# A change to a kernel

A Trainium2 kernel in raw Bass. Each change is traced through the code before it is run; then its result is given, and at the end why.

## The inputs

From the reference program:

~~~python
kernel_name = 'mk_metaformer_d1_conv_nchw384_r2_16ce35'
~~~

The reference program's inputs, by name, type and shape:

~~~text
x: float32 [16, 192, 32, 32]
L0_conv_temperature: float32 [8, 1, 1]
L0_conv_qkv_w: float32 [576, 192]
L0_conv_qkv_b: float32 [576]
L0_conv_proj_w: float32 [192, 192]
L0_conv_proj_b: float32 [192]
L0_ffn_gate_w: float32 [192, 4]
L0_ffn_gate_b: float32 [4]
L0_ffn_w1: float32 [4, 192, 768]
L0_ffn_b1: float32 [4, 768]
L0_ffn_w2: float32 [4, 768, 192]
L0_ffn_b2: float32 [4, 192]
~~~

## The kernel

This version passes the check below. Parts that the changes do not touch are left out, as marked.

~~~python
from contextlib import ExitStack
import concourse.bass as bass
from concourse import mybir
F32 = mybir.dt.float32
F16 = mybir.dt.float16
I32 = mybir.dt.int32
ALU = mybir.AluOpType
ACT = mybir.ActivationFunctionType
AX = mybir.AxisListType
B, C, NTOK = 16, 192, 1024
NH, HD = 8, 24
P = 128
HC = C // 2
NT = NTOK // P
# ... lines 15 to 23 stand in the diff
UNITS = NH * NT
PRING = 8
QRING = 2
LN1_EPS, LN2_EPS, NORM_EPS = 1e-6, 1e-5, 1e-12
MAGIC = 1597463007.0
PRODUCTS = [(0, 0, P), (1, 1, P), (2, 2, P), (0, 3, P), (1, 4, 64)]
class Steps:
    def __init__(self, eng, sem, base=0):
        self.eng, self.sem, self.base, self.n = eng, sem, base, 0
    def mark(self, ins):
        ins.then_inc(self.sem, 1)
        self.n += 1
        return self.n
    def wait(self, n):
        self.eng.wait_ge(self.sem, self.base + n)
    def now(self, ins):
        self.wait(self.mark(ins))
# ... lines 41 to 49 left out
def mean_and_var(eng, steps, stats, mean, var, t, eps, done=None):
# ... lines 51 to 54 left out
    steps.mark(eng.tensor_scalar(t, t, 0.5, 0.0, ALU.mult, ALU.add))
    steps.now(eng.tensor_scalar(var, var, 1.0 / C, eps, ALU.mult, ALU.add))
    steps.now(eng.tensor_tensor(t, t, t, ALU.mult))
    last = eng.tensor_tensor(var, var, t, ALU.add)
    if done is None:
# ... lines 60 to 65 stand in the diff
        out += [(k, r - lag) for lag, k in enumerate("abc") if 0 <= r - lag < NT]
    return out
ROUND0, ROUND = 13, 5
POST_SLOTS = [(1, 3, 4), (1, 3, 4)] + [(3, 4)] * (NT - 1)
def unit_jobs():
    post = iter(post_order())
    jobs = {u: [("x", u)] for u in range(NT)}
    jobs.update({u: [next(post)] for u in range(NT, ROUND0 - 1)})
    jobs[ROUND0 - 1] = [("n", 0)]
    for r in range(NT + 2):
        u = ROUND0 + ROUND * r
        jobs.update({u + v: [] for v in range(ROUND)})
        if r < NT:
# ... lines 79 to 94 stand in the diff
    return not isinstance(img, int) or img + 1 < B
def has_post(img):
    return not isinstance(img, int) or img >= 1
def jobs_at(img, u):
# ... lines 99 to 111 stand in the diff
        return ctx.enter_context(nc.semaphore(name))
    x_img = x.rearrange("b (k c) h w -> b c k (h w)", k=2)
    x1_img = x1_tokens.rearrange("(b t p) c -> b p t c", p=P, t=NT)
    ident = sb("ident", [P, P])
    ident16 = sb("ident16", [P, P], F16)
    w_qkv = sb("w_qkv", [P, 5, QKV], F16)
    w_proj = sb("w_proj", [HC, 2, C])
    bias_qkv = sb("bias_qkv", [P, QKV])
# ... lines 120 to 127 stand in the diff
    var = sb("var", [P, NT])
    rstd = sb("rstd", [P, NT])
    tmp8 = sb("tmp8", [P, NT])
# ... lines 131 to 144 stand in the diff
    o_rec = sb("o_rec", [P, NH])
    o_t = sb("o_t", [HC, 2, 2, P])
    x1 = sb("x1", [P, NT, C])
    flat = probs[:, :, :].rearrange("p r n -> p (r n)")
    w_src = flat[0:HC, 0:6 * 2 * C].rearrange("p (j c) -> p j c", j=6)
    p_src = flat[0:HC, 2304:2304 + 2 * C].rearrange("p (j c) -> p j c", j=2)
    w_f32 = flat[:, 3072:3072 + 3 * QKV].rearrange("p (s n) -> p s n", s=3)
    ps_s = ctx.enter_context(nc.psum_tensor("ps_s", [P, 2, 2, HALF], F32))
    ps_o = ctx.enter_context(nc.psum_tensor("ps_o", [P, 2, HALF], F32))
    ps_m = ctx.enter_context(nc.psum_tensor("ps_m", [P, 2, HALF], F32))
    s_const = sem("s_const")
    s_zero = sem("s_zero")
    s_x1_free = sem("s_x1_free")
    s_wload = sem("s_wload")
    s_bload = sem("s_bload")
# ... lines 160 to 165 stand in the diff
            wv = qkv_w.rearrange("(j r) c -> r j c", r=HC)
# ... lines 167 to 175 stand in the diff
            pool.memset(ident16[:, :], 0.0).then_inc(s_zero, 1)
            pool.wait_ge(s_zero, 2)
            for m in (ident, ident16):
                pool.affine_select(out=m[:, :], in_=m[:, :], compare_op=ALU.not_equal, fill=1.0, base=0,
                                   pattern=[[-1, P]], channel_multiplier=1).then_inc(s_const, 1)
            own = Steps(pool, s_const, 2)
            own.now(pool.memset(v_aug[:, :, :, :, HD:HD + 1], 1.0))
            own.now(pool.memset(v_aug[:, :, :, :, HD + 1:32], 0.0))
            pool.memset(x1[:, 0, 0:1], 0.0).then_inc(s_x1_free, 16)
        @block.tensor
        def _(pe):
            pe.wait_ge(s_const, 1)
            pe.wait_ge(s_wload, 48)
            n = 0
            for s, lo in ((0, 0), (1, P), (2, 64)):
                for j in range(6):
                    if n >= 2:
                        pe.wait_ge(s_wt_free, n - 1)
                    pe.transpose(ps_m[:, n % 2, 0:HC], w_src[:, j, lo:lo + P], ident[0:HC, 0:HC]).then_inc(s_wt, 1)
                    n += 1
            for k in range(2):
                for j in range(2):
                    pe.wait_ge(s_wt_free, n - 1)
                    pe.transpose(ps_m[0:HC, n % 2, 0:HC], p_src[:, j, k * HC:(k + 1) * HC],
                                 ident[0:HC, 0:HC]).then_inc(s_wt, 1)
                    n += 1
        @block.vector
        def _(dve):
            st = Steps(dve, s_setup)
            n = 0
            for s in range(3):
                for j in range(6):
                    dve.wait_ge(s_wt, n + 1)
                    dve.tensor_scalar(w_f32[:, s, j * HC:(j + 1) * HC], ps_m[:, n % 2, 0:HC], WSCALE, None,
                                      ALU.mult).then_inc(s_wt_free, 1)
                    n += 1
            for k in range(2):
                for j in range(2):
                    dve.wait_ge(s_wt, n + 1)
                    dve.tensor_copy(w_proj[:, k, j * HC:(j + 1) * HC],
                                    ps_m[0:HC, n % 2, 0:HC]).then_inc(s_wt_free, 1)
                    n += 1
            dve.wait_ge(s_wt_free, n)
            st.now(dve.tensor_copy(w_qkv[:, 0:3, :], w_f32))
            st.now(dve.tensor_tensor(w_qkv[:, 3, :], w_f32[:, 0, :], w_qkv[:, 0, :], ALU.subtract))
            st.now(dve.tensor_tensor(w_qkv[0:64, 4, :], w_f32[0:64, 1, :], w_qkv[0:64, 1, :], ALU.subtract))
            dve.wait_ge(s_bload, 48)
            st.now(dve.memset(minus_half[:, :], -0.5))
            st.now(dve.tensor_scalar(shift[:, 0, :], temps[:, :], -1.0, None, ALU.mult))
# ... lines 225 to 231 stand in the diff
    s_xn = sem("s_xn")
    s_qk = sem("s_qk")
    s_scores = sem("s_scores")
    s_probs = sem("s_probs")
# ... lines 236 to 240 left out
    s_res = sem("s_res")
    s_sumsq = sem("s_sumsq")
    s_inv = sem("s_inv")
    s_post = sem("s_post")
    def wait_taken(eng, img, job):
# ... lines 246 to 259 stand in the diff
    def scores(pe, img, par, u):
        g, m, j = u // (UNITS // 2), u % (UNITS // 2) // GH, u % GH
        h = g * GH + j
        if u == 0:
            last = jobs_of(img - 1)
            for kind in "qk":
                wait_taken(pe, img, last.index((kind, NT - 1)) - len(last))
# ... lines 267 to 274 stand in the diff
        g, m = p // (UNITS // 4), p % (UNITS // 4) // 2
        if f == 0:
            pe.wait_ge(s_probs, UNITS * img + 2 * p + 2)
        if p % (UNITS // 4) == 0 and not (isinstance(img, int) and img == 0 and g == 0):
            pe.wait_ge(s_o, 4 * img + 2 * g + f - 1)
        for u in (2 * p, 2 * p + 1):
            j = u % GH
            mm = pe.matmul(ps_o[32 * j:32 * j + 32, f, :], v_aug[:, par, m, g * GH + j, :],
                           probs[:, u % PRING, f * HALF:(f + 1) * HALF], start=(m == 0), stop=(m == NT - 1))
        mm.then_inc(s_pv, 1)
    def products(pe, out, slot, cols):
        for i, (c, w, rows) in enumerate(PRODUCTS):
            mm = pe.matmul(out, xn_t[0:rows, slot, c, :], w_qkv[0:rows, w, cols], start=(i == 0), stop=(i == 4))
# ... lines 288 to 295 stand in the diff
        if kind == "x":
            if t == 0:
                pe.wait_ge(s_x, 16 * (img + 2))
            for k in range(2):
                mm = pe.transpose(bank[:, k * HC:(k + 1) * HC], x_in[:, k, tile], ident[0:HC, 0:HC])
        elif kind == "n":
            pe.wait_ge(s_xn, npre + t + 1)
            b16 = bank.bitcast(F16)
            for k in range(3):
                mm = pe.transpose(b16[:, k * P:(k + 1) * P], xn_split[:, t % 2, k * P:(k + 1) * P], ident16[:, :])
        elif kind in "uv":
# ... lines 307 to 309 left out
            mm = products(pe, bank[:, 0:QCOLS], t % 2, slice(off, off + QCOLS))
        elif kind in "qk":
            if kind == "q":
                pe.wait_ge(s_qk, npre + t + 1)
            b16 = bank.bitcast(F16)
            for h in range(NH):
                mm = pe.transpose(b16[0:4 * HD, h * P:(h + 1) * P],
                                  qk_split[:, t % QRING, NH * "qk".index(kind) + h, :, :].rearrange("p a d -> p (a d)"),
                                  ident16[:, :])
        elif kind == "a":
            if t == 0:
                pe.wait_ge(s_o, 4 * img)
            for g in range(2):
                mm = pe.transpose(bank[:, g * P:(g + 1) * P], o_sb[:, 1 - par, g, tile], ident[:, :])
        elif kind == "b":
            wait_taken(pe, img, ("a", t))
            for k in range(2):
                mm = pe.transpose(bank[0:HC, k * P:(k + 1) * P], o_norm[:, t % 2, k * HC:(k + 1) * HC], ident[:, :])
        else:
            wait_taken(pe, img, ("b", t))
            for k in range(2):
                mm = pe.matmul(bank[:, 0:C], o_t[:, t % 2, k, :], w_proj[:, k, :], start=(k == 0), stop=(k == 1))
        mm.then_inc(s_job, 1)
    def pe_image(pe, img, par, attend=True):
# ... lines 334 to 344 left out
    def act_image(act, img, par, attend=True):
        n = 0
        for u in range(UNITS):
            if attend:
                act.wait_ge(s_scores, UNITS * img + u + 1)
                if not (isinstance(img, int) and UNITS * img + u < PRING):
                    act.wait_ge(s_pv, UNITS * img + 2 * ((u - PRING) // 2) + 2)
                h = u // (UNITS // 2) * GH + u % GH
# ... lines 353 to 366 stand in the diff
        dve.wait_ge(s_pv, UNITS * img + UNITS // 2 * (g + 1) - 1 + f)
# ... lines 368 to 375 stand in the diff
        nxt = 1 - par
        if kind == "x":
            if t == 0 and not (isinstance(img, int) and img == -1):
                dve.wait_ge(s_res, img + 1)
            dve.bn_stats(stats[:, t, :], bank[:, 0:C])
            dve.tensor_copy(x_tok[:, t, :], bank[:, 0:C]).then_inc(s_job_done, 1)
        elif kind == "u":
            dve.scalar_tensor_tensor(qk[:, t, :, :].rearrange("p h d -> p (h d)")[:, 0:QCOLS], bank[:, 0:QCOLS],
                                     1.0 / WSCALE, bias_qkv[:, 0:QCOLS], ALU.mult, ALU.add).then_inc(s_job_done, 1)
        elif kind == "v":
            dve.scalar_tensor_tensor(v_aug[:, nxt, t, :, 0:HD], bank[:, HC:HC + C].rearrange("p (h d) -> p h d", d=HD),
                                     1.0 / WSCALE, bias_qkv[:, 2 * C:QKV].rearrange("p (h d) -> p h d", d=HD),
# ... lines 388 to 395 stand in the diff
            post.now(dve.reciprocal(o_rec[:, :], o[:, :, HD]))
            dve.tensor_tensor(o_norm[:, t % 2, :].rearrange("p (h d) -> p h d", d=HD), o[:, :, 0:HD],
                              o_rec[:, :].unsqueeze(2).to_broadcast([P, NH, HD]), ALU.mult).then_inc(s_job_done, 1)
        elif kind == "b":
            dve.tensor_copy(o_t[:, t % 2, :, :].rearrange("p k n -> p (k n)"),
                            bank[0:HC, 0:2 * P]).then_inc(s_job_done, 1)
        else:
            if t == 0:
                dve.wait_ge(s_x1_free, 16 * img)
                if not has_pre(img):
                    dve.wait_ge(s_res, img)
            dve.tensor_tensor(x1[:, t, :], bank[:, 0:C], x_res[:, nxt, t, :], ALU.add).then_inc(s_job_done, 1)
    def split_rows(dve, img, t, pre):
        if t == 0:
            dve.wait_ge(s_rstd, img + 2)
        else:
            dve.wait_ge(s_xn, NT * (img + 1) + t)
# ... lines 413 to 417 left out
        dve.tensor_tensor(xn_split[:, t % 2, C:2 * C], xn[:, :], xn_split[:, t % 2, 0:C],
                          ALU.subtract).then_inc(s_xn, 1)
    def head_norms(dve, img, t, pre):
        wait_taken(dve, img, ("v", t))
        if not (isinstance(img, int) and img == -1 and t == 0):
            dve.wait_ge(s_sumsq, NT * (img + 1) + t)
        pre.now(dve.tensor_tensor(qk_sq[:, :, :], qk[:, t, :, :], qk[:, t, :, :], ALU.mult))
        dve.tensor_reduce(sumsq[:, t, :], qk_sq[:, :, :], AX.X, ALU.add).then_inc(s_sumsq, 1)
    def split_heads(dve, img, t, pre, part):
        q2, k2 = (qk[:, t, NH * i:NH * (i + 1), :].unsqueeze(2).to_broadcast([P, NH, 2, HD]) for i in range(2))
        qs, ks = (qk_split[:, t % QRING, NH * i:NH * (i + 1), :, :] for i in range(2))
        if part == 0:
            dve.wait_ge(s_inv, NT * (img + 1) + t + 1)
            pre.now(dve.scalar_tensor_tensor(qk[:, t, :, :],
                                             inv_norm[:, t, :].unsqueeze(2).to_broadcast([P, 2 * NH, HD]),
                                             1.0 / NORM_EPS, qk[:, t, :, :], ALU.min, ALU.mult))
        elif part == 1:
            if t >= QRING:
                wait_taken(dve, img, ("k", t - QRING))
            pre.mark(dve.tensor_copy(qs[:, :, 0:4:2, :], q2))
            pre.now(dve.tensor_copy(ks[:, :, 0:2, :], k2))
            pre.mark(dve.tensor_tensor(qs[:, :, 1:4:2, :], q2, qs[:, :, 0:4:2, :], ALU.subtract))
        else:
            dve.tensor_tensor(ks[:, :, 2:4, :], k2, ks[:, :, 0:2, :], ALU.subtract).then_inc(s_qk, 1)
    def pool_image(pool, img, par):
        pool.wait_ge(s_var, img + 2)
        pool.tensor_tensor(rstd[:, :], var[:, :], minus_half[:, 0:NT], ALU.pow).then_inc(s_rstd, 1)
        for t in range(NT):
            pool.wait_ge(s_sumsq, NT * (img + 1) + t + 1)
# ... lines 447 to 451 left out
        pool.tensor_tensor(x_res[:, 1 - par, :, :], x_tok[:, :, :],
                           bias_proj[:, :].unsqueeze(1).to_broadcast([P, NT, C]), ALU.add).then_inc(s_res, 1)
    def dve_image(dve, img, par, attend=True):
        n = 0
        pre = Steps(dve, s_pre, PRE_STEPS * (img + 1))
        post = Steps(dve, s_post, POST_STEPS * (img - 1))
        if has_pre(img) and not (isinstance(img, int) and img == -1):
            dve.wait_ge(s_xn, NT * (img + 1))
            dve.wait_ge(s_qk, NT * (img + 1))
        for u in range(UNITS):
            if u in (1, 2) and has_post(img):
                take_o(dve, img - 1, 1 - par, 1, u - 1)
# ... lines 464 to 472 stand in the diff
                    mean_and_var(dve, pre, stats, mean[:, :], var[:, :], tmp8[:, :], LN1_EPS, s_var)
                if u == ROUND0 - 2:
                    for t in range(2):
                        split_rows(dve, img, t, pre)
# ... lines 477 to 486 stand in the diff
            assert pre.n == PRE_STEPS, (pre.n, PRE_STEPS)
# ... lines 488 to 494 stand in the diff
                for k in range(2):
                    sp_image(sp, i * 2 + 1 + k)
            sp_image(sp, B - 1)
            sp_image(sp, B)
            sp.wait_ge(s_x1_free, 16 * (B + 1))
        @block.tensor
        def _(pe):
            pe_image(pe, -1, 1, attend=False)
            pe_image(pe, 0, 0)
            with pe.Fori(0, B // 2 - 1) as i:
                for k in range(2):
                    pe_image(pe, i * 2 + 1 + k, 1 - k)
            pe_image(pe, B - 1, 1)
            pe_image(pe, B, 0, attend=False)
        @block.scalar
        def _(act):
            act_image(act, -1, 1, attend=False)
            act_image(act, 0, 0)
            with act.Fori(0, B // 2 - 1) as i:
# ... lines 514 to 519 stand in the diff
            pool_image(pool, 0, 0)
            with pool.Fori(0, B // 2 - 1) as i:
                for k in range(2):
                    pool_image(pool, i * 2 + 1 + k, 1 - k)
        @block.vector
        def _(dve):
            dve_image(dve, -1, 1, attend=False)
            dve_image(dve, 0, 0)
            with dve.Fori(0, B // 2 - 1) as i:
                for k in range(2):
                    dve_image(dve, i * 2 + 1 + k, 1 - k)
            dve_image(dve, B - 1, 1)
            dve_image(dve, B, 0, attend=False)
BT = 4
BTOK = BT * P
NBLK = B * NTOK // BTOK
STEPS = NE * NK
# ... lines 537 to 543 stand in the diff
    post = not isinstance(blk, int) or blk >= 1
    pre = not isinstance(blk, int) or blk + 1 < NBLK
    jobs = []
    if post and F_AT <= n < F_AT + BT:
# ... lines 548 to 552 left out
    return jobs
def mlp_job_base(blk):
    if isinstance(blk, int) and blk <= 0:
        return (BT + 1) * (blk + 1)
# ... lines 557 to 563 stand in the diff
        return ctx.enter_context(nc.semaphore(name))
    x1_blk = x1_tokens.rearrange("(q t p) c -> q p t c", p=P, t=BT)
# ... lines 566 to 582 stand in the diff
    var = sb("m_var", [P, BT])
    rstd = sb("m_rstd", [P, BT])
    tmp4 = sb("m_tmp4", [P, BT])
# ... lines 586 to 600 left out
    gates_w = sb("gates_w", [P, 2, BT, NE])
    y_out = sb("y_out", [HC, 2, BTOK])
    ps_h = ctx.enter_context(nc.psum_tensor("ps_h", [P, HBUF, BTOK], F32))
# ... lines 604 to 644 stand in the diff
        def _(pool):
            pool.memset(ident[:, :], 0.0).then_inc(s_zero, 1)
            pool.memset(ident16[:, :], 0.0).then_inc(s_zero, 1)
            pool.memset(lower[:, :, :], 0.0).then_inc(s_zero, 1)
            pool.wait_ge(s_zero, 3)
            for m in (ident, ident16):
                pool.affine_select(out=m[:, :], in_=m[:, :], compare_op=ALU.not_equal, fill=1.0, base=0,
                                   pattern=[[-1, P]], channel_multiplier=1).then_inc(s_const, 1)
            own = Steps(pool, s_const, 2)
            for i in range(1, NE):
                own.now(pool.memset(lower[:, i, 0:i], 1.0))
            pool.memset(y_out[:, 0, 0:1], 0.0).then_inc(s_out, 16)
        @block.tensor
        def _(pe):
            pe.wait_ge(s_const, 1)
            pe.wait_ge(s_bl, 16 * 7)
            pe.transpose(ps_j[:, 0:NE * NK], stage_b[:, :], ident[0:NE * NK, 0:NE * NK]).then_inc(s_b1, 1)
# ... lines 662 to 677 stand in the diff
    s_w1 = sem("m_h")
    s_gelu = sem("m_gelu")
    s_h = sem("m_hsplit")
# ... lines 681 to 689 left out
    def sp_block(sp, blk, img, half):
        if not isinstance(blk, int) or blk >= 1:
            sp.wait_ge(s_job_done, mlp_job_base(blk) + BT)
            sp.dma_start(out_img[img][:, :, half * BTOK:(half + 1) * BTOK], y_out[:, :, :]).then_inc(s_out, 16)
        if not isinstance(blk, int) or blk + 2 < NBLK:
            nxt = blk + 2 if isinstance(blk, int) else (blk + 2) % NBLK
            sp.wait_ge(s_acc0, blk + 2)
            sp.dma_start(x1_in[:, :, :], x1_blk[nxt]).then_inc(s_x1, 16)
    def first_product(pe, blk, par, n):
# ... lines 699 to 703 left out
        for i, (c, w, rows) in enumerate(PRODUCTS):
            mm = pe.matmul(ps_h[:, n % HBUF, :], w1_sb[0:rows, e, w, k * P:(k + 1) * P], xn_t[0:rows, par, c, :],
                           start=(i == 0), stop=(i == 4))
        mm.then_inc(s_w1, 1)
    def second_product(pe, blk, n):
# ... lines 709 to 712 left out
        for t in range(BT):
            y = ps_y[:, e % 2, t // 2, (t % 2) * C:(t % 2 + 1) * C]
            tok = slice(t * P, (t + 1) * P)
            for i, (hp, wp) in enumerate(((0, 0), (0, 1), (1, 0))):
                mm = pe.matmul(y, h_split[:, n % HSPLIT, hp, tok], w2_sb[:, e, wp, k, :],
                               start=(k == 0 and i == 0 and t % 2 == 0), stop=(k == NK - 1 and i == 2),
                               skip_group_check=True)
        mm.then_inc(s_w2, 1)
    def pe_mlp_job(pe, blk, par, base, j, job):
        kind, t = job
        if not (first(blk) and j == 0):
            pe.wait_ge(s_job_done, base + j)
        if kind == "f":
            if t == 0:
                pe.wait_ge(s_acc, NE * blk)
            for k in range(2):
                mm = pe.transpose(ps_j[0:HC, k * P:(k + 1) * P], acc[:, 1 - par, t, k * HC:(k + 1) * HC], ident[:, :])
        elif kind == "n":
# ... lines 731 to 733 left out
            for k in range(3):
                mm = pe.transpose(b16[:, k * P:(k + 1) * P], xn_split[:, t, k * P:(k + 1) * P], ident16[:, :])
        else:
            for t in range(BT):
                for i, (c, w, rows) in enumerate(PRODUCTS):
                    mm = pe.matmul(ps_j[:, t * NE:(t + 1) * NE], xn_t[0:rows, 1 - par, c, t * P:(t + 1) * P],
                                   wg_sb[0:rows, w, :], start=(i == 0), stop=(i == 4))
        mm.then_inc(s_job, 1)
    def pe_block(pe, blk, par, main=True):
# ... lines 743 to 753 left out
    def act_block(act, blk, main=True):
        for n in range(STEPS):
            if main:
# ... lines 757 to 759 left out
                act.activation(h_split[:, n % HSPLIT, 0, :], ps_h[:, n % HBUF, :], ACT.Gelu, bias=bias1[:, n:n + 1],
                               scale=1.0 / WSCALE)
                if not (isinstance(blk, int) and STEPS * blk + n < HBUF):
                    act.wait_ge(s_h, STEPS * blk + n - HBUF + 1)
                act.activation(h_f32[:, n % HBUF, :], ps_h[:, n % HBUF, :], ACT.Gelu, bias=bias1[:, n:n + 1],
                               scale=1.0 / WSCALE).then_inc(s_gelu, 1)
# ... lines 766 to 775 left out
    def add_expert(dve, blk, par, e, own):
        dve.wait_ge(s_w2, STEPS * blk + (e + 1) * NK)
        for t in range(BT):
            ins = dve.scalar_tensor_tensor(acc[:, par, t, :], ps_y[:, e % 2, t // 2, (t % 2) * C:(t % 2 + 1) * C],
# ... lines 780 to 784 left out
    def mlp_dve_job(dve, blk, par, base, j, job, pre):
        kind, t = job
# ... lines 787 to 827 left out
    def start_acc(dve, blk, nxt, t, pre):
        src = x1_in[:, t, :]
        for e in range(NE):
            ins = dve.scalar_tensor_tensor(acc[:, nxt, t, :], bias2[:, e, :], gates[:, nxt, t, e:e + 1], src,
                                           ALU.mult, ALU.add)
            src = acc[:, nxt, t, :]
# ... lines 834 to 838 left out
    def dve_block(dve, blk, par, main=True):
# ... lines 840 to 842 left out
        nxt = 1 - par
        pre = Steps(dve, s_pre, MLP_PRE_STEPS * (blk + 1))
# ... lines 845 to 847 left out
        for n in range(STEPS):
# ... lines 849 to 852 left out
            if has_pre:
                if n == 3:
                    dve.wait_ge(s_x1, 16 * (blk + 2))
# ... lines 856 to 862 left out
                if n == 8:
                    if not first(blk):
                        dve.wait_ge(s_xn, blk + 1)
# ... lines 866 to 871 left out
                if n == 10:
                    dve.tensor_tensor(xn_split[:, :, C:2 * C], xn[:, :, :], xn_split[:, :, 0:C],
                                      ALU.subtract).then_inc(s_xn, 1)
# ... lines 875 to 877 left out
            if has_pre:
                if n == GATE_AT:
                    gate_weights(dve, blk, nxt, pre)
                if n in (18, 19, 21, 22):
                    start_acc(dve, blk, nxt, (18, 19, 21, 22).index(n), pre)
        if has_pre:
            assert pre.n == MLP_PRE_STEPS, pre.n
# ... lines 885 to 891 stand in the diff
                for k in range(2):
                    sp_block(sp, i * 2 + 1 + k, i, k)
            sp_block(sp, NBLK - 1, B - 1, 0)
            sp_block(sp, NBLK, B - 1, 1)
            sp.wait_ge(s_out, 16 * (NBLK + 1))
        @block.tensor
        def _(pe):
            pe_block(pe, -1, 1, main=False)
            pe_block(pe, 0, 0)
            with pe.Fori(0, NBLK // 2 - 1) as i:
                for k in range(2):
                    pe_block(pe, i * 2 + 1 + k, 1 - k)
            pe_block(pe, NBLK - 1, 1)
            pe_block(pe, NBLK, 0, main=False)
        @block.scalar
        def _(act):
            act_block(act, -1, main=False)
            act_block(act, 0)
            with act.Fori(0, NBLK // 2 - 1) as i:
                for k in range(2):
                    act_block(act, i * 2 + 1 + k)
            act_block(act, NBLK - 1)
        @block.gpsimd
        def _(pool):
            pool_block(pool, 0)
            with pool.Fori(0, NBLK // 2 - 1) as i:
                for k in range(2):
                    pool_block(pool, i * 2 + 1 + k)
            pool_block(pool, NBLK - 1)
        @block.vector
        def _(dve):
            dve_block(dve, -1, 1, main=False)
            dve_block(dve, 0, 0)
            with dve.Fori(0, NBLK // 2 - 1) as i:
                for k in range(2):
                    dve_block(dve, i * 2 + 1 + k, 1 - k)
            dve_block(dve, NBLK - 1, 1)
            dve_block(dve, NBLK, 0, main=False)
_INS = ['x', 'L0_conv_temperature', 'L0_conv_qkv_w', 'L0_conv_qkv_b', 'L0_conv_proj_w', 'L0_conv_proj_b',
        'L0_ffn_gate_w', 'L0_ffn_gate_b', 'L0_ffn_w1', 'L0_ffn_b1', 'L0_ffn_w2', 'L0_ffn_b2']
_OUTS = [((B, C, 32, 32), 'float32')]
# ... lines 933 to 942 stand in the diff
    from concourse.bass_utils import run_bass_kernel_spmd as _run
    nc = _bacc.Bacc("TRN2", target_bir_lowering=False, num_devices=1)
    arrays, args = {}, []
    for name in _INS:
        a = _np.ascontiguousarray(inputs[name])
        arrays[f"in_{name}_dram"] = a
        args.append(nc.dram_tensor(f"in_{name}_dram", a.shape, mybir.dt.from_np(a.dtype), kind="ExternalInput").ap())
    for i, (shape, dtype) in enumerate(_OUTS):
        dt = mybir.dt.from_np(_np.dtype(dtype))
        args.append(nc.dram_tensor(f"out_{i}_dram", shape, dt, kind="ExternalOutput").ap())
# ... lines 953 to 955 left out
~~~

## The check

Each version is built for the chip and then run in the instruction-level simulator with its race detector on. The run must end, and the outputs must be finite and agree with the reference within bounds. A version can fail by a data race, a semaphore race, a deadlock, NaN or inf, wrong values, a read of memory that it has not written, or a refusal by the build. The simulator fills memory that was never written with NaN and refuses most reads of bytes that still belong to an earlier tile.

## Change 1, to the kernel above

~~~diff
--- before.py
+++ after.py
@@ -15,9 +15,11 @@
 HALF = 512
 QKV = 3 * C
 QCOLS = QKV // 2
+WSCALE = 64.0
 NE, HID = 4, 4 * C
 NK = HID // P
-WSCALE = 64.0
+WPIECES = 5
+WUNIT = 12
 EXP_RANGE = 60.0
 KROWS = 4 * HD
 GH = NH // 2
@@ -60,6 +62,56 @@
         steps.now(last)
     else:
         last.then_inc(done, 1)
+class Mlp:
+    def __init__(self, nc, ctx):
+        def sb(name, shape, dt=F32):
+            return ctx.enter_context(nc.sbuf_tensor(name, shape, dt))
+        even = sb("even", [P, 2 * NH * NTOK], F16)
+        self.w1 = even[:, 0:NE * 5 * HID].rearrange("p (e s n) -> p e s n", e=NE, s=5)
+        self.stacks_even = even[0:KROWS, :].rearrange("p (a h n) -> p a h n", a=2, h=NH)
+        heads = sb("heads", [P, NE * 2 * NK * C], F16)
+        nqk = NT * 2 * C
+        self.w2 = heads[:, :].rearrange("p (e s k c) -> p e s k c", e=NE, s=2, k=NK)
+        self.qk = heads[:, 0:2 * nqk].bitcast(F32).rearrange("p (t h d) -> p t h d", t=NT, h=2 * NH)
+        self.qk_split = heads[:, 2 * nqk:2 * nqk + QRING * 8 * C].rearrange("p (r h a d) -> p r h a d", r=QRING, a=4, d=HD)
+        tokens = sb("tokens", [P, 2 * NTOK + NT * C])
+        self.stage1 = tokens[:, 0:3 * HID].rearrange("p (s n) -> p s n", s=3)
+        self.stage2 = tokens[:, 3 * HID:3 * HID + NK * C].rearrange("p (k c) -> p k c", k=NK)
+        self.x_in = tokens[0:HC, 0:2 * NTOK].rearrange("p (k n) -> p k n", k=2)
+        self.x_tok = tokens[:, 2 * NTOK:].rearrange("p (t c) -> p t c", t=NT)
+        self.stage_g = sb("stage_g", [P, 3, NE])
+        self.stage_b = sb("stage_b", [NE * NK, P])
+        self.bias2 = sb("bias2", [P, NE, C])
+        self.bias_g = sb("bias_g", [P, NE])
+        self.s_bl = ctx.enter_context(nc.semaphore("m_b_load"))
+        self.s_load = ctx.enter_context(nc.semaphore("m_w_load"))
+        self.s_split = ctx.enter_context(nc.semaphore("m_w_split"))
+    def load_small(self, dma, gate_w, gate_b, b1, b2):
+        for s, (lo, hi) in enumerate(((0, P), (P, C), (64, C))):
+            dma(self.stage_g[0:hi - lo, s, :], gate_w[lo:hi, :]).then_inc(self.s_bl, 16)
+        dma(self.stage_g[64:P, 1, :], gate_w[0:64, :]).then_inc(self.s_bl, 16)
+        dma(self.stage_b[:, :], b1.rearrange("e (k p) -> (e k) p", p=P)).then_inc(self.s_bl, 16)
+        dma(self.bias2[:, :, :], b2.rearrange("(a e) c -> a e c", a=1).to_broadcast([P, NE, C])).then_inc(self.s_bl, 16)
+        dma(self.bias_g[:, :], gate_b.rearrange("(a e) -> a e", a=1).to_broadcast([P, NE])).then_inc(self.s_bl, 16)
+    def load_expert(self, sp, e, w1, w2):
+        for s, (lo, hi, at) in enumerate(((0, P, 0), (P, C, 0), (64, C, 0))):
+            sp.dma_start(self.stage1[at:at + hi - lo, s, :], w1[e, lo:hi, :]).then_inc(self.s_load, 16)
+        sp.dma_start(self.stage1[64:P, 1, :], w1[e, 0:64, :]).then_inc(self.s_load, 16)
+        sp.dma_start(self.stage2[:, :, :], w2[e].rearrange("(k p) c -> p k c", p=P)).then_inc(self.s_load, 16)
+    def split_piece(self, dve, e, i):
+        w1, w2, a, b = self.w1, self.w2, self.stage1, self.stage2
+        if i == 0:
+            dve.wait_ge(self.s_load, 80 * (e + 1))
+        if i < 2:
+            dst, src = ((w1[:, e, 0:3, :], a[:, :, :]), (w2[:, e, 0, :, :], b[:, :, :]))[i]
+            dve.tensor_scalar(dst, src, WSCALE, None, ALU.mult).then_inc(self.s_split, 1)
+            return
+        if i == 2:
+            dve.wait_ge(self.s_split, WPIECES * e + 2)
+        src, hi, lo = ((a[:, 0, :], w1[:, e, 0, :], w1[:, e, 3, :]),
+                       (a[0:64, 1, :], w1[0:64, e, 1, :], w1[0:64, e, 4, :]),
+                       (b[:, :, :], w2[:, e, 0, :, :], w2[:, e, 1, :, :]))[i - 2]
+        dve.scalar_tensor_tensor(lo, src, WSCALE, hi, ALU.mult, ALU.subtract).then_inc(self.s_split, 1)
 def post_order():
     out = []
     for r in range(NT + 2):
@@ -79,16 +131,15 @@
             jobs[u].append(("u", r))
             jobs[u + 1].append(("v", r))
         if r >= 2:
-            jobs[u].append(("q", r - 2))
-            jobs[u + 2].append(("k", r - 2))
+            jobs[u + 1].append(("q", r - 2))
+            jobs[u + 3].append(("k", r - 2))
         if r + 1 < NT:
             jobs[u + 2].append(("n", r + 1))
         for v in POST_SLOTS[r] if r <= NT else ():
             jobs[u + v].append(next(post))
-    assert next(post, None) is None and jobs[ROUND0 + ROUND * (NT + 1) + 2][-1] == ("k", NT - 1)
+    assert next(post, None) is None and jobs[ROUND0 + ROUND * (NT + 1) + 3][-1] == ("k", NT - 1)
     return jobs
 JOBS = unit_jobs()
-ON_SCALAR = "kn"
 PRE_STEPS = 63
 POST_STEPS = 8
 def has_pre(img):
@@ -99,13 +150,19 @@
     return [(k, t) for k, t in JOBS.get(u, []) if (has_post(img) if k in "abc" else has_pre(img))]
 def jobs_of(img):
     return [j for u in range(UNITS) for j in jobs_at(img, u)]
-def count(jobs, scalar=None):
-    return sum(scalar is None or (k in ON_SCALAR) == scalar for k, _ in jobs)
+def on_scalar(img, kind):
+    if isinstance(img, int) and img == -1:
+        return kind in "qkn"
+    if isinstance(img, int) and img == B:
+        return kind == "b"
+    return kind in "qn"
+def count(img, jobs, scalar=None):
+    return sum(scalar is None or on_scalar(img, k) == scalar for k, _ in jobs)
 def jobs_before(img, scalar=None):
     if isinstance(img, int) and img <= 1 or isinstance(img, int) and img == B:
-        return sum(count(jobs_of(i), scalar) for i in range(-1, img))
-    return jobs_before(1, scalar) + count(jobs_of(2), scalar) * (img - 1)
-def attention_phase(nc, ctx, x, temp, qkv_w, qkv_b, proj_w, proj_b, x1_tokens):
+        return sum(count(i, jobs_of(i), scalar) for i in range(-1, img))
+    return jobs_before(1, scalar) + count(2, jobs_of(2), scalar) * (img - 1)
+def attention_phase(nc, ctx, mlp, mlp_args, x, temp, qkv_w, qkv_b, proj_w, proj_b, x1_tokens):
     def sb(name, shape, dt=F32):
         return ctx.enter_context(nc.sbuf_tensor(name, shape, dt))
     def sem(name):
@@ -120,8 +177,7 @@
     bias_proj = sb("bias_proj", [P, C])
     temps = sb("temps", [P, NH])
     shift = sb("shift", [P, 2, NH])
-    x_in = sb("x_in", [HC, 2, NTOK])
-    x_tok = sb("x_tok", [P, NT, C])
+    x_in, x_tok = mlp.x_in, mlp.x_tok
     x_res = sb("x_res", [P, 2, NT, C])
     stats = sb("stats", [P, NT, 6])
     mean = sb("mean", [P, NT])
@@ -131,14 +187,13 @@
     xn = sb("xn", [P, C])
     xn_split = sb("xn_split", [P, 2, 2 * C], F16)
     xn_t = sb("xn_t", [P, 2, 3, P], F16)
-    qk = sb("qk", [P, NT, 2 * NH, HD])
+    qk, qk_split = mlp.qk, mlp.qk_split
     qk_sq = sb("qk_sq", [P, 2 * NH, HD])
     sumsq = sb("sumsq", [P, NT, 2 * NH])
     inv_norm = sb("inv_norm", [P, NT, 2 * NH])
     minus_half = sb("minus_half", [P, 2 * NH])
-    qk_split = sb("qk_split", [P, QRING, 2 * NH, 4, HD], F16)
     v_aug = sb("v_aug", [P, 2, NT, NH, 32])
-    stacks = sb("stacks", [KROWS, 2, 2, NH, NTOK], F16)
+    stacks = [mlp.stacks_even, sb("stacks_odd", [KROWS, 2, NH, NTOK], F16)]
     probs = sb("probs", [P, PRING, NTOK])
     o_sb = sb("o_sb", [P, 2, 2, NTOK])
     o_norm = sb("o_norm", [P, 2, C])
@@ -160,6 +215,7 @@
     s_wt = sem("s_wt")
     s_wt_free = sem("s_wt_free")
     s_setup = sem("s_setup")
+    s_x = sem("s_x")
     with nc.Block() as block:
         @block.sync
         def _(sp):
@@ -167,9 +223,14 @@
             sp.dma_start(w_src[:, :, 0:C], wv).then_inc(s_wload, 16)
             sp.dma_start(w_src[:, :, C:2 * C], wv).then_inc(s_wload, 16)
             sp.dma_start(p_src, proj_w.rearrange("(j r) c -> r j c", r=HC)).then_inc(s_wload, 16)
+            sp.dma_start(x_in[:, :, :], x_img[0]).then_inc(s_x, 16)
             sp.dma_start(bias_qkv[:, :], qkv_b.rearrange("(a n) -> a n", a=1).to_broadcast([P, QKV])).then_inc(s_bload, 16)
             sp.dma_start(bias_proj[:, :], proj_b.rearrange("(a n) -> a n", a=1).to_broadcast([P, C])).then_inc(s_bload, 16)
             sp.dma_start(temps[:, :], temp.rearrange("h a b -> (a b) h").to_broadcast([P, NH])).then_inc(s_bload, 16)
+        @block.scalar
+        def _(act):
+            gate_w, gate_b, w1, b1, w2, b2 = mlp_args
+            mlp.load_small(act.dma_start, gate_w, gate_b, b1, b2)
         @block.gpsimd
         def _(pool):
             pool.memset(ident[:, :], 0.0).then_inc(s_zero, 1)
@@ -225,7 +286,6 @@
             st.now(dve.tensor_tensor(shift[:, 1, :], shift[:, 0, :], temps[:, :], ALU.max))
             st.now(dve.tensor_scalar(shift[:, 0, :], shift[:, 1, :], -EXP_RANGE, 0.0, ALU.add, ALU.max))
             st.now(dve.tensor_scalar(shift[:, 1, :], shift[:, 0, :], -1.0, None, ALU.mult))
-    s_x = sem("s_x")
     s_job = sem("s_job")
     s_job_done = sem("s_job_done")
     s_job_act = sem("s_job_act")
@@ -246,14 +306,27 @@
         n = job if isinstance(job, int) else jobs_of(img).index(job)
         if n < 0:
             img, n = img - 1, n + len(jobs_of(img - 1))
-        scalar = jobs_of(img)[n][0] in ON_SCALAR
+        scalar = on_scalar(img, jobs_of(img)[n][0])
         eng.wait_ge(s_job_act if scalar else s_job_done,
-                    jobs_before(img, scalar) + count(jobs_of(img)[:n + 1], scalar))
+                    jobs_before(img, scalar) + count(img, jobs_of(img)[:n + 1], scalar))
+    def job_bank(img, n):
+        if isinstance(img, int) and img == B and n % 6 >= 2:
+            return ps_s[:, (n % 6 - 2) // 2, n % 2, :]
+        return ps_m[:, n % 2, :]
     def sp_image(sp, img):
         if not isinstance(img, int) or img + 2 < B:
             sp.wait_ge(s_job, jobs_before(img) + jobs_of(img).index(("x", NT - 1)) + 1)
             nxt = img + 2 if isinstance(img, int) else (img + 2) % B
             sp.dma_start(x_in[:, :, :], x_img[nxt]).then_inc(s_x, 16)
+        if isinstance(img, int) and img == B - 1:
+            sp.wait_ge(s_job, jobs_before(B - 1))
+            sp.wait_ge(s_x, 16 * (B + 1))
+            sp.wait_ge(s_xn, NT * B)
+            sp.wait_ge(s_res, B)
+            for e in range(NE):
+                if e:
+                    sp.wait_ge(mlp.s_split, WPIECES * e)
+                mlp.load_expert(sp, e, mlp_args[2], mlp_args[4])
         if has_post(img):
             wait_taken(sp, img, ("c", NT - 1))
             sp.dma_start(x1_img[img - 1], x1[:, :, :]).then_inc(s_x1_free, 16)
@@ -267,8 +340,8 @@
         if not (isinstance(img, int) and UNITS * img + u < 2):
             pe.wait_ge(s_probs, UNITS * img + (u - 1))
         for f in range(2):
-            mm = pe.matmul(ps_s[:, u % 2, f, :], stacks[:, par, 1, h, m * P:(m + 1) * P],
-                           stacks[:, par, 0, h, f * HALF:(f + 1) * HALF], start=True, stop=True)
+            mm = pe.matmul(ps_s[:, u % 2, f, :], stacks[par][:, 1, h, m * P:(m + 1) * P],
+                           stacks[par][:, 0, h, f * HALF:(f + 1) * HALF], start=True, stop=True)
         mm.then_inc(s_scores, 1)
     def pv(pe, img, par, k):
         p, f = k // 2, k % 2
@@ -288,8 +361,13 @@
         return mm
     def pe_job(pe, img, par, n, job):
         kind, t = job
-        bank = ps_m[:, n % 2, :]
-        if not (isinstance(img, int) and img == -1 and n < 2):
+        bank = job_bank(img, n)
+        if isinstance(img, int) and img == B and n == 2:
+            pe.wait_ge(s_probs, UNITS * B)
+        elif isinstance(img, int) and img == B and n > 2:
+            if n >= 6:
+                wait_taken(pe, img, n - 6)
+        elif not (isinstance(img, int) and img == -1 and n < 2):
             wait_taken(pe, img, n - 2)
         tile = slice(t * P, (t + 1) * P)
         npre = NT * (img + 1)
@@ -353,14 +431,18 @@
                 act.activation(probs[:, u % PRING, :], ps_s[:, u % 2, :, :].rearrange("p f n -> p (f n)"),
                                ACT.Exp, bias=shift[:, 1, h:h + 1], scale=temps[:, h:h + 1]).then_inc(s_probs, 1)
             for kind, t in jobs_at(img, u):
-                if kind in ON_SCALAR:
+                scalar, bank = on_scalar(img, kind), job_bank(img, n)
+                if scalar:
                     act.wait_ge(s_job, jobs_before(img) + n + 1)
-                if kind == "n":
+                if scalar and kind == "n":
                     act.activation(xn_t[:, t % 2, :, :].rearrange("p k n -> p (k n)"),
-                                   ps_m[:, n % 2, :].bitcast(F16)[:, 0:3 * P], ACT.Copy).then_inc(s_job_act, 1)
-                elif kind in ON_SCALAR:
-                    act.activation(stacks[:, 1 - par, "qk".index(kind), :, t * P:(t + 1) * P],
-                                   ps_m[:, n % 2, :].bitcast(F16)[0:KROWS, :].rearrange("p (h n) -> p h n", h=NH),
+                                   bank.bitcast(F16)[:, 0:3 * P], ACT.Copy).then_inc(s_job_act, 1)
+                elif scalar and kind == "b":
+                    act.activation(o_t[:, t % 2, :, :].rearrange("p k n -> p (k n)"), bank[0:HC, 0:2 * P],
+                                   ACT.Copy).then_inc(s_job_act, 1)
+                elif scalar:
+                    act.activation(stacks[1 - par][:, "qk".index(kind), :, t * P:(t + 1) * P],
+                                   bank.bitcast(F16)[0:KROWS, :].rearrange("p (h n) -> p h n", h=NH),
                                    ACT.Copy).then_inc(s_job_act, 1)
                 n += 1
     def take_o(dve, img, par, g, f):
@@ -368,8 +450,8 @@
         dve.tensor_copy(o_sb[:, par, g, f * HALF:(f + 1) * HALF], ps_o[:, f, :]).then_inc(s_o, 1)
     def dve_job(dve, img, par, n, job, pre, post):
         kind, t = job
-        done = jobs_before(img, False) + count(jobs_of(img)[:n], False)
-        bank = ps_m[:, n % 2, :]
+        done = jobs_before(img, False) + count(img, jobs_of(img)[:n], False)
+        bank = job_bank(img, n)
         dve.wait_ge(s_job, jobs_before(img) + n + 1)
         if not (isinstance(img, int) and img == -1 and n == 0):
             dve.wait_ge(s_job_done, done)
@@ -388,8 +470,8 @@
                                      ALU.mult, ALU.add)
             dve.scalar_tensor_tensor(qk[:, t, :, :].rearrange("p h d -> p (h d)")[:, QCOLS:2 * C], bank[:, 0:HC],
                                      1.0 / WSCALE, bias_qkv[:, QCOLS:2 * C], ALU.mult, ALU.add).then_inc(s_job_done, 1)
-        elif kind == "q":
-            dve.tensor_copy(stacks[:, nxt, 0, :, t * P:(t + 1) * P],
+        elif kind in "qk":
+            dve.tensor_copy(stacks[nxt][:, "qk".index(kind), :, t * P:(t + 1) * P],
                             bank.bitcast(F16)[0:KROWS, :].rearrange("p (h n) -> p h n", h=NH)).then_inc(s_job_done, 1)
         elif kind == "a":
             o = bank[:, 0:2 * P].rearrange("p (h d) -> p h d", d=32)
@@ -464,9 +546,16 @@
             if u in (33, 34) and attend:
                 take_o(dve, img, par, 0, u - 33)
             for job in jobs_at(img, u):
-                if job[0] not in ON_SCALAR:
+                if not on_scalar(img, job[0]):
                     dve_job(dve, img, par, n, job, pre, post)
                 n += 1
+            if isinstance(img, int) and img == B - 1 and WUNIT <= u and (u % WUNIT) < WPIECES and u // WUNIT <= NE:
+                if u == WUNIT:
+                    dve.wait_ge(s_probs, UNITS * (B - 1))
+                    dve.wait_ge(s_sumsq, NT * B)
+                    dve.wait_ge(s_qk, NT * B)
+                    dve.wait_ge(s_job, jobs_before(B - 1))
+                mlp.split_piece(dve, u // WUNIT - 1, u % WUNIT)
             if has_pre(img):
                 if u == NT:
                     wait_taken(dve, img, ("x", NT - 1))
@@ -477,10 +566,10 @@
                 r, v = divmod(u - ROUND0, ROUND)
                 if v == 1 and 0 <= r < NT:
                     head_norms(dve, img, r, pre)
-                if v == 2 and 0 <= r and r + 2 < NT:
+                if v in (0, 2, 3) and 0 < r <= NT:
+                    split_heads(dve, img, r - 1, pre, (0, 2, 3).index(v))
+                if v == 4 and 0 <= r and r + 2 < NT:
                     split_rows(dve, img, r + 2, pre)
-                if v in (0, 3, 4) and 0 < r <= NT:
-                    split_heads(dve, img, r - 1, pre, (0, 3, 4).index(v))
         if has_post(img):
             assert post.n == POST_STEPS, post.n
         if has_pre(img):
@@ -488,7 +577,6 @@
     with nc.Block() as block:
         @block.sync
         def _(sp):
-            sp.dma_start(x_in[:, :, :], x_img[0]).then_inc(s_x, 16)
             sp_image(sp, -1)
             sp_image(sp, 0)
             with sp.Fori(0, B // 2 - 1) as i:
@@ -514,6 +602,7 @@
                 for k in range(2):
                     act_image(act, i * 2 + 1 + k, 1 - k)
             act_image(act, B - 1, 1)
+            act_image(act, B, 0, attend=False)
         @block.gpsimd
         def _(pool):
             pool_image(pool, -1, 1)
@@ -537,7 +626,6 @@
 LAG = 2
 HBUF, HSPLIT = 3, 4
 MLP_PRE_STEPS = 59
-SPLIT_STEPS = 3
 F_AT, N_AT, G_AT = 4, 11, 15
 EXP_AT, GATE_AT = 16, 17
 def mlp_jobs_at(blk, n):
@@ -557,7 +645,7 @@
     if isinstance(blk, int) and blk == NBLK:
         return mlp_job_base(blk - 1) + BT
     return 2 * (BT + 1) + (2 * BT + 1) * (blk - 1)
-def mlp_phase(nc, ctx, x1_tokens, gate_w, gate_b, w1, b1, w2, b2, out):
+def mlp_phase(nc, ctx, mlp, x1_tokens, out):
     def sb(name, shape, dt=F32):
         return ctx.enter_context(nc.sbuf_tensor(name, shape, dt))
     def sem(name):
@@ -566,17 +654,11 @@
     out_img = out.rearrange("b (k c) h w -> b c k (h w)", k=2)
     ident = sb("m_ident", [P, P])
     ident16 = sb("m_ident16", [P, P], F16)
-    w1_sb = sb("w1_sb", [P, NE, 5, HID], F16)
-    w2_sb = sb("w2_sb", [P, NE, 2, NK, C], F16)
+    w1_sb, w2_sb = mlp.w1, mlp.w2
     wg_sb = sb("wg_sb", [P, 5, NE], F16)
     bias1 = sb("bias1", [P, NE * NK])
-    bias2 = sb("bias2", [P, NE, C])
-    bias_g = sb("bias_g", [P, NE])
+    bias2, bias_g, stage_g, stage_b = mlp.bias2, mlp.bias_g, mlp.stage_g, mlp.stage_b
     lower = sb("lower", [P, NE, NE])
-    stage1 = sb("stage1", [P, 2, 3, HID])
-    stage2 = sb("stage2", [P, 2, NK, C])
-    stage_g = sb("stage_g", [P, 3, NE])
-    stage_b = sb("stage_b", [NE * NK, P])
     x1_in = sb("x1_in", [P, BT, C])
     stats = sb("m_stats", [P, BT, 6])
     mean = sb("m_mean", [P, BT])
@@ -604,41 +686,20 @@
     ps_y = ctx.enter_context(nc.psum_tensor("ps_y", [P, 2, 2, 512], F32))
     ps_j = ctx.enter_context(nc.psum_tensor("ps_j", [P, 512], F32))
     s_zero, s_const = sem("m_zero"), sem("m_const")
-    s_wl = [sem(f"m_w1_load{e}") for e in range(2)]
-    s_bl = sem("m_b_load")
+    s_bl = mlp.s_bl
     s_b1 = sem("m_b1")
     s_hi = sem("m_hi")
+    s_x1 = sem("m_x1")
     s_setup = sem("m_setup")
     s_out = sem("m_out")
-    def weight_parts(e):
-        a, b = stage1[:, e % 2, :, :], stage2[:, e % 2, :, :]
-        return [(a[:, 0, :], w1_sb[:, e, 0, :], w1_sb[:, e, 3, :]),
-                (a[0:64, 1, :], w1_sb[0:64, e, 1, :], w1_sb[0:64, e, 4, :]),
-                (b, w2_sb[:, e, 0, :, :], w2_sb[:, e, 1, :, :])]
     gate_parts = [(stage_g[:, 0, :], wg_sb[:, 0, :], wg_sb[:, 3, :]),
                   (stage_g[0:64, 1, :], wg_sb[0:64, 1, :], wg_sb[0:64, 4, :])]
     with nc.Block() as block:
         @block.sync
         def _(sp):
-            for e in range(NE):
-                if e >= 2:
-                    sp.wait_ge(s_setup, SPLIT_STEPS * (e - 1))
-                for s, (lo, hi, at) in enumerate(((0, P, 0), (P, C, 0), (64, C, 0))):
-                    sp.dma_start(stage1[at:at + hi - lo, e % 2, s, :], w1[e, lo:hi, :]).then_inc(s_wl[e % 2], 16)
-                sp.dma_start(stage1[64:P, e % 2, 1, :], w1[e, 0:64, :]).then_inc(s_wl[e % 2], 16)
-                sp.dma_start(stage2[:, e % 2, :, :], w2[e].rearrange("(k p) c -> p k c", p=P)).then_inc(s_wl[e % 2], 16)
+            sp.dma_start(x1_in[:, :, :], x1_blk[0]).then_inc(s_x1, 16)
         @block.scalar
         def _(act):
-            for s, (lo, hi) in enumerate(((0, P), (P, C), (64, C))):
-                act.dma_start(stage_g[0:hi - lo, s, :], gate_w[lo:hi, :]).then_inc(s_bl, 16)
-            act.dma_start(stage_g[64:P, 1, :], gate_w[0:64, :]).then_inc(s_bl, 16)
-            act.dma_start(stage_b[:, :], b1.rearrange("e (k p) -> (e k) p", p=P)).then_inc(s_bl, 16)
-            act.dma_start(bias2[:, :, :], b2.rearrange("(a e) c -> a e c", a=1).to_broadcast([P, NE, C])).then_inc(s_bl, 16)
-            act.dma_start(bias_g[:, :], gate_b.rearrange("(a e) -> a e", a=1).to_broadcast([P, NE])).then_inc(s_bl, 16)
-            for e in range(NE):
-                act.wait_ge(s_wl[e % 2], 80 * (e // 2 + 1))
-                act.activation(w1_sb[:, e, 0:3, :], stage1[:, e % 2, :, :], ACT.Copy, scale=WSCALE)
-                act.activation(w2_sb[:, e, 0, :, :], stage2[:, e % 2, :, :], ACT.Copy, scale=WSCALE).then_inc(s_hi, 1)
             act.wait_ge(s_bl, 16 * 7)
             act.activation(wg_sb[:, 0:3, :], stage_g[:, :, :], ACT.Copy, scale=WSCALE).then_inc(s_hi, 1)
         @block.gpsimd
@@ -662,16 +723,11 @@
         @block.vector
         def _(dve):
             st = Steps(dve, s_setup)
-            for e in range(NE):
-                dve.wait_ge(s_hi, e + 1)
-                for a, hi, lo in weight_parts(e):
-                    st.mark(dve.scalar_tensor_tensor(lo, a, WSCALE, hi, ALU.mult, ALU.subtract))
-            dve.wait_ge(s_hi, NE + 1)
+            dve.wait_ge(s_hi, 1)
             for a, hi, lo in gate_parts:
                 st.mark(dve.scalar_tensor_tensor(lo, a, WSCALE, hi, ALU.mult, ALU.subtract))
             dve.wait_ge(s_b1, 1)
             dve.tensor_copy(bias1[:, :], ps_j[:, 0:NE * NK])
-    s_x1 = sem("m_x1")
     s_job = sem("m_job")
     s_job_done = sem("m_job_done")
     s_xn = sem("m_xn")
@@ -885,7 +941,6 @@
     with nc.Block() as block:
         @block.sync
         def _(sp):
-            sp.dma_start(x1_in[:, :, :], x1_blk[0]).then_inc(s_x1, 16)
             sp_block(sp, -1, 0, 0)
             sp_block(sp, 0, 0, 0)
             with sp.Fori(0, NBLK // 2 - 1) as i:
@@ -933,10 +988,13 @@
 def metaformer_block(nc, x, temp, qkv_w, qkv_b, proj_w, proj_b, gate_w, gate_b, w1, b1, w2, b2, out, x1_tokens=None):
     if x1_tokens is None:
         x1_tokens = nc.dram_tensor("x1_tokens", [B * NTOK, C], F32, kind="Internal").ap()
-    with ExitStack() as ctx:
-        attention_phase(nc, ctx, x, temp, qkv_w, qkv_b, proj_w, proj_b, x1_tokens)
-    with ExitStack() as ctx:
-        mlp_phase(nc, ctx, x1_tokens, gate_w, gate_b, w1, b1, w2, b2, out)
+    mlp_args = (gate_w, gate_b, w1, b1, w2, b2)
+    with ExitStack() as both:
+        mlp = Mlp(nc, both)
+        with ExitStack() as ctx:
+            attention_phase(nc, ctx, mlp, mlp_args, x, temp, qkv_w, qkv_b, proj_w, proj_b, x1_tokens)
+        with ExitStack() as ctx:
+            mlp_phase(nc, ctx, mlp, x1_tokens, out)
 def kernel(**inputs):
     import numpy as _np
     import concourse.bacc as _bacc
~~~

### Trace

1. The diff in order.
- Constants: WSCALE moves; WPIECES=5, WUNIT=12 are new.
- `Mlp`: `even`, `heads`, `tokens` overlay w1/stacks, w2/qk/qk_split and staging/x_in/x_tok; semaphores s_bl, s_load, s_split.
- `unit_jobs`: q and k move one unit later.
- `on_scalar`, `count`, `jobs_before`: the engine now depends on the image.
- Setup: x_in load and small MLP loads move into the first block.
- `job_bank`: image B also uses the four banks of ps_s.
- `sp_image(B-1)`: loads the experts.
- `act_image`/`dve_job`: q on ACT, k on DVE, b on ACT in image B.
- `dve_image`: weight pieces, new split slots.
- MLP phase: weight setup removed, x1_in load earlier.

2. Shapes. `even` has 2*8*1024=16384 fp16; w1 needs 4*5*768=15360. `heads` has 9216 fp16; qk takes 6144 and qk_split 3072, ending exactly at 9216. `tokens` has 3584 fp32; staging needs 2304+1152=3456, x_in and x_tok 2048+1536=3584. All fit.

3. Does the attention phase still fit? Mlp holds 32768+18432+14336+48+512+3072+16=69184 bytes. The phase's own tensors: up to shift 11232, x_res 12288, stats to tmp8 320, xn, xn_split, xn_t 3840, qk_sq, sumsq, inv_norm, minus_half 2624, v_aug 16384, stacks_odd 32768, probs 32768, o_sb 16384, o_norm, o_rec, o_t 3616, x1 6144: 138368. The total is 207552 against the about 208 KiB usable per the Trainium skill's SBUF page. About 5,200 bytes remain. The MLP phase drops 27648 of staging and gains 14336+2048, so it shrinks.

4. Schedule. The last round is r=9, u=58; q(7) at 59, k(7) at 61, which the assertion names. Post slots: 4+3+3+14=24 jobs, unchanged. Does q see its data? Split of t=r-1 ends at round r, v=3; q(t) is at round t+2, v=1, and PE also waits s_qk. Part 1 for t waits k(t-2), placed at round t, v=3, while part 1 runs at round t+1, v=2. That wait is on an earlier DVE job, so there is no cycle. split_rows(r+2) at v=4 precedes n(r+2) at round r+1, v=2. Its left-out lines are unchanged and hold nothing that this move puts ahead of its producer, as n(r) is a round earlier.

5. Do the split counters agree? `wait_taken` with a symbolic image and n<0 treats image 0 as a full image. It evaluates before(1) minus one full image plus the count up to the last jobs. The tail (q7, k7, no post after round 8) is identical, with the same engines for image 0 and later, so the value is right. For img=0 the predecessor is integer -1, where `return kind in "qkn"` applies, and the counts use `count(i, jobs_of(i), scalar)`. Image 15 has no pre jobs; jobs_before(15) covers images 1..14 by the formula. ACT and DVE apply the same predicate that PE uses.

6. Stacks writers. Image -1 has par 1 and writes stacks[0]; image 0 reads it. Image 14 reads even and writes odd; image 15 reads odd. A k copy on DVE waits s_job of its transpose, which follows the prior image's scores on PE; the TensorE page says matmuls complete in program order.

7. Can w1 pieces overwrite live stacks_even? `dve.wait_ge(s_probs, UNITS * (B - 1))` is 960, all exps through image 14, hence all its scores. Closed. For w2 over qk_split, `dve.wait_ge(s_job, jobs_before(B - 1))` covers PE's q and k transposes; s_qk at 128 covers the last split.

8. Can expert loads hit live x_in or x_tok? Loads of x: one in setup plus images -1..14, 17 in all, matching `sp.wait_ge(s_x, 16 * (B + 1))`. The symbolic image 14 does load x_img[0] needlessly, and this wait includes it. x_tok readers: s_xn 8*16=128 for DVE, s_res 16 for POOL. PE transposes: s_job. All readers are covered.

9. Load and split handshake. Five DMAs per expert give 80; DVE waits 80*(e+1). Before expert e the queue waits 5*e on s_split, so no increments of two experts mix. Piece 2 waits 5e+2, so hi parts are complete before subtraction. Pieces run at u=12..16, 24..28, 36..40, 48..52: twenty. All stage1 rows have data: slot 1 gets 0:64 from rows 128..191 and 64:128 from rows 0..63.

10. Is there a deadlock because `sp_image(15)` stores x1 only after expert 3's load? DVE's c(0) in image 15 needs s_x1_free 240: the initial 16 plus fourteen stores, all issued by sp_image(14). DVE therefore reaches unit 40, SP proceeds, then stores. Image B needs 256, which that store supplies.

11. Image B banks. n%6=2,3,4,5 give ps_s [0,0],[0,1],[1,0],[1,1]; 0 and 1 give ps_m. n=2 waits s_probs 1024, so ACT has read every score; n=3..5 follow on PE. n>=6 waits n-6, the same bank. n=0,1 wait jobs 22 and 23 of image 15, which used banks 0 and 1. Does dropping the n-2 wait expose o_norm or o_t? a(t) rewrites the slot read by b(t-2), an earlier PE job; b(t) rewrites that of c(t-2), also earlier. Both writers wait s_job for their own job. PE's c waits b through s_job_act, and `act_image(act, B, 0, attend=False)` runs it. ACT reading PSUM and writing SBUF is legal.

12. MLP phase. bias2, bias_g and stage tiles are persistent; `act.wait_ge(s_bl, 16 * 7)` matches seven DMAs. s_hi now has one increment and DVE waits 1. x1_in reads x1_blk[0] after SP's wait of 16*17, memset plus sixteen stores. Block 0's reader waits s_x1 from 16. The weights were finished on DVE in the earlier block, before this phase starts.

13. The riskiest new access is expert staging and w1/w2 written over attention buffers in image 15; steps 7 and 8 close it through s_probs 960, s_job, s_x 272, s_xn 128 and s_res 16. The tight point is the space margin of about 5,200 bytes. No fault was found, so the forecast is a pass, with some doubt left on SBUF room and the omitted pe_image lines.

Verdict before the run: it passes the check (chance of passing: 82 in 100).

### Result

The version passed the check.

## Why change 1 passed

A near version failed with a data race:

~~~text
RaceCondition: Single-core race (core 0)
WRITE(tokens) without proper synchronization with prior op WRITE(tokens) that updates s_x to 272, but this WRITE only waited on s_x >= 256. Both are SDMA packets (numbered per (queue, engine) ring, over the whole run, in the order their producers registered them): prior is packets on HWDGE queue of SP (qSPDynamicHW) engines 0,1,2,3,4,5,6,7,8,9,10,11,12,13,14,15 (#35 on engine 0); current is packets on HWDGE queue of SP (qSPDynamicHW) engines 0,1,2,3,4,5,6,7,8,9,10,11,12,13,14,15 (#37 on engine 0): the two DMAs spray these bytes over their engines differently (or the simulator does not know whi [cut]
[cut]
~~~

From that version to this one:

~~~diff
--- before.py
+++ after.py
@@ -321,4 +321,5 @@
         if isinstance(img, int) and img == B - 1:
             sp.wait_ge(s_job, jobs_before(B - 1))
+            sp.wait_ge(s_x, 16 * (B + 1))
             sp.wait_ge(s_xn, NT * B)
             sp.wait_ge(s_res, B)
~~~

The weakest place is the reuse of `tokens`. `x_in` is `tokens[0:HC, 0:2 * NTOK]` and `stage1` is `tokens[:, 0:3 * HID]`, so their columns 0 to 2047 overlap.

The x loads are one in setup plus one in each of images -1 to 14. Image 14 runs inside `Fori`, so the test `not isinstance(img, int) or img + 2 < B` lets it load `x_img[0]` again. That makes 17 loads and a final `s_x` of 272.

No job reads this last load. `sp.wait_ge(s_job, jobs_before(B - 1))` therefore proves only what PE waited for in image 14: `pe.wait_ge(s_x, 16 * (img + 2))`, which is 256. The near version's message says the same: a prior write that brings `s_x` to 272, and a later write that waited only on 256. The later write is likely an early `stage1` load of `load_expert`.

`sp.wait_ge(s_x, 16 * (B + 1))` waits for 272 and closes this. The rule comes from the message and the Trainium skill's DMA page: sharing a queue does not order one DMA's write after an earlier DMA's write, and the full semaphore count shows that the data has landed. Without the line, late x data could land over staged weights on a chip (not run).

The trace in hindsight. Step 8 decided it: 17 loads, the needless one of image 14 included, and a wait of 272.

Step 4 is false in "That wait is on an earlier DVE job": for image -1 `on_scalar` returns `kind in "qkn"`, so k is an ACT job there. It still sits at an earlier unit (round t, v=3, against round t+1, v=2), so no cycle follows.

Step 4 also rests on left-out lines of `split_rows`. The pass settles the doubts about SBUF room (207552 bytes of about 208 KiB recounts) and the omitted `pe_image` lines as far as the check goes.

To carry over. When a buffer filled by DMA is handed to a new use, count every load issued to it, including a prefetch that a symbolic loop index lets through and nobody reads. Check that the new writer waits for the full semaphore count of the last one.
